# A change to a kernel

A Trainium2 kernel in Tile for eight cores. Each change is traced through the code before it is run; then its result is given, and at the end why.

## The inputs

From the reference program:

~~~python
kernel_name = 'mk_sandwich_d1_jaxref_r8_4fcaf9'
~~~

The reference program's inputs, by name, type and shape, before any split over the cores:

~~~text
L0_attn_x: bfloat16 [32, 256, 128]
L0_attn_in_proj_w: bfloat16 [128, 512]
L0_attn_conv_w: bfloat16 [256, 1, 3]
L0_attn_conv_b: bfloat16 [256]
L0_attn_x_proj_w: bfloat16 [256, 288]
L0_attn_dt_proj_w: bfloat16 [256, 256]
L0_attn_dt_proj_b: bfloat16 [256]
L0_attn_out_proj_w: bfloat16 [256, 128]
L0_attn_A_log: bfloat16 [256, 16]
L0_attn_D_param: bfloat16 [256]
L0_ffn_gate_w: bfloat16 [16, 128]
L0_ffn_Wg: bfloat16 [16, 256, 128]
L0_ffn_Wu: bfloat16 [16, 256, 128]
L0_ffn_Wd: bfloat16 [16, 128, 256]
L0_ffn_Ws_g: bfloat16 [256, 128]
L0_ffn_Ws_u: bfloat16 [256, 128]
L0_ffn_Ws_d: bfloat16 [128, 256]
~~~

## The kernel

This version passes the check below.

~~~python
import numpy as np
import ml_dtypes
from concourse import mybir
import concourse.bass as bass
A = mybir.AluOpType
F = mybir.ActivationFunctionType
X = mybir.AxisListType.X
BF = mybir.dt.bfloat16
F32 = mybir.dt.float32
U32 = mybir.dt.uint32
def input_shard_spec():
    return {"L0_attn_x": (("core_a", "core_b", "hbm"), None, None)}
def kernel(tc, ins, outs):
    nc = tc.nc
    out = outs[0]
    I = {k.replace("L0_attn_", "").replace("L0_ffn_", ""): v for k, v in ins.items()}
    bf = ml_dtypes.bfloat16
    eye = np.eye(128, dtype=np.float32)
    cb_np = np.zeros((128, 128 + 32), np.float32)
    cb_np[:, :128] = eye
    cb_np[:, 128:160] = np.arange(1, 33)[None, :]
    const_b = nc.inline_tensor(cb_np.astype(bf), name="const_b")
    cf_np = np.zeros((128, 128 + 8 + 4 + 4), np.float32)
    cf_np[:, 140:144] = -0.5
    cf_np[:, :128] = eye
    cf_np[:, 128:136] = (np.arange(128)[:, None] % 8 == np.arange(8)[None])
    cf_np[:, 136:140] = (np.arange(128)[:, None] // 32 == np.arange(4)[None])
    const_f = nc.inline_tensor(cf_np, name="const_f")
    with tc.sbuf_pool(name="w", bufs=1) as wp, \
            tc.sbuf_pool(name="a", bufs=2) as ap_, \
            tc.sbuf_pool(name="po", bufs=1) as po, \
            tc.sbuf_pool(name="sc", bufs=3) as sp, \
            tc.psum_pool(name="rep", bufs=2) as prep_, \
            tc.psum_pool(name="yp", bufs=1) as pyp, \
            tc.psum_pool(name="mi", bufs=3) as pm:
        V, S, G, T = nc.vector, nc.scalar, nc.gpsimd, nc.tensor
        xall = wp.tile([128, 8, 128], BF, name="xall")
        xv = I["x"].rearrange("b (p s) d -> p b (s d)", s=2)
        xw = xall[:].rearrange("p (b s) d -> p b (s d)", s=2)
        nc.sync.dma_start(out=xw[:, 0:2], in_=xv[:, 0:2])
        cw = wp.tile([128, 256, 3], BF, name="cw")
        nc.scalar.dma_start(out=cw[:].rearrange("p c k -> p (c k)"),
                          in_=I["conv_w"].rearrange("c o k -> o (c k)").to_broadcast([128, 768]))
        win = wp.tile([128, 512], BF, name="win")
        nc.scalar.dma_start(out=win[:], in_=I["in_proj_w"][:, :])
        alog = wp.tile([128, 2, 16], BF, name="alog")
        nc.sync.dma_start(out=alog[:], in_=I["A_log"].rearrange("(k p) n -> p k n", p=128))
        cb = wp.tile([128, 160], BF, name="cb")
        nc.sync.dma_start(out=cb[:], in_=const_b[:, :])
        cf = wp.tile([128, 144], F32, name="cf")
        nc.scalar.dma_start(out=cf[:], in_=const_f[:, :])
        wx = wp.tile([128, 2, 288], BF, name="wx")
        nc.sync.dma_start(out=wx[:], in_=I["x_proj_w"].rearrange("(k p) n -> p k n", p=128))
        wdt = wp.tile([128, 2, 256], BF, name="wdt")
        nc.sync.dma_start(out=wdt[:], in_=I["dt_proj_w"].rearrange("(k p) n -> p k n", p=128))
        cbr = wp.tile([1, 256], BF, name="cbr")
        nc.scalar.dma_start(out=cbr[:], in_=I["conv_b"].rearrange("(o c) -> o c", o=1))
        vecs = wp.tile([128, 2, 2], BF, name="vecs")
        with nc.allow_non_contiguous_dma(reason="tiny"):
            for i, k in enumerate(("dt_proj_b", "D_param")):
                nc.sync.dma_start(out=vecs[:, i, :], in_=I[k].rearrange("(k p) -> p k", p=128))
        wxT = wp.tile([128, 2, 256], BF, name="wxT")
        nc.sync.dma_start_transpose(out=wxT[:], in_=I["x_proj_w"][:, 0:256])
        nc.sync.dma_start(out=xw[:, 2:4], in_=xv[:, 2:4])
        wobd = wp.tile([128, 8, 4, 128], BF, name="wobd")
        wgT = wp.tile([128, 16, 256], BF, name="wgT")
        wuT = wp.tile([128, 16, 256], BF, name="wuT")
        wdT = wp.tile([128, 2, 16, 128], BF, name="wdT")
        wsT = wp.tile([128, 2, 256], BF, name="wsT")
        wsd = wp.tile([128, 2, 128], BF, name="wsd")
        gwT = wp.tile([128, 16], BF, name="gwT")
        G.memset(wobd[:].rearrange("p a b c -> p (a b c)").bitcast(F32), 0.0)
        def late_loads(after):
            for w_ in (wgT, wuT, wdT):
                S.copy(w_[0:1, 0, 0:1] if w_ is not wdT else w_[0:1, 0, 0, 0:1], after)
            for j in range(4):
                nc.sync.dma_start(out=wobd[32 * j:32 * j + 32, :, j, :],
                                  in_=I["out_proj_w"].rearrange("(g e) m -> g e m", e=8))
            nc.sync.dma_start_transpose(out=gwT[:], in_=I["gate_w"][:, :])
            nc.sync.dma_start_transpose(out=wsT[:, 0, :], in_=I["Ws_g"][:, :])
            nc.sync.dma_start_transpose(out=wsT[:, 1, :], in_=I["Ws_u"][:, :])
            nc.sync.dma_start_transpose(out=wsd[:], in_=I["Ws_d"][:, :])
            nc.sync.dma_start_transpose(out=wgT[:].rearrange("p e f -> p (e f)"), in_=I["Wg"].rearrange("e f d -> (e f) d"))
            nc.sync.dma_start_transpose(out=wuT[:].rearrange("p e f -> p (e f)"), in_=I["Wu"].rearrange("e f d -> (e f) d"))
            nc.sync.dma_start_transpose(out=wdT[:].rearrange("p k e m -> p k (e m)"), in_=I["Wd"].rearrange("e f d -> (e f) d"))
        idb = cb[:, 0:128]
        iota = cb[:, 128:160]
        idf = cf[:, 0:128]
        mask8 = cf[:, 128:136]
        mask4 = cf[:, 136:140]
        neghalf = cf[:, 140:144]
        ones = wp.tile([1, 512], BF, name="ones")
        G.memset(ones[:], 1.0)
        ones32 = wp.tile([32, 256], BF, name="ones32")
        G.memset(ones32[:], 1.0)
        NQ, TC = 4, 64
        NT = 256 // TC
        das = [wp.tile([128, 8, 2, TC + 1], F32, name=f"da{i}") for i in range(3)]
        bbs = [wp.tile([128, 8, 2, TC + 1], BF, name=f"bb{i}") for i in range(3)]
        for i in range(3):
            G.memset(das[i][:, :, :, 0:1], 0.0)
            G.memset(bbs[i][:, :, :, 0:1], 0.0)
        dscr = [[nc.dram_tensor(f"dscr{hb}{k}", [NT, 8, 16, 2 * TC], BF) for k in range(2)] for hb in range(2)]
        def ln_stats(srcs, n, eps=1e-5):
            st = ap_.tile([128, n, 6], F32, name="st")
            mv = ap_.tile([128, n, 2], F32, name="mv")
            for i, s_ in enumerate(srcs):
                V.bn_stats(out=st[:, i, :], in_=s_)
            for i in range(n):
                V.bn_aggr(out=mv[:, i, :], in_=st[:, i, :])
            rs = ap_.tile([128, n], F32, name="rs")
            V.tensor_scalar(rs[:], mv[:, :, 1], eps, None, A.add)
            G.tensor_tensor(rs[:], rs[:], neghalf[:, :n], A.pow)
            return mv, rs
        def nmr(mv, rs):
            nm = ap_.tile([128, 4], F32, name="nm")
            V.scalar_tensor_tensor(nm[:], mv[:, :, 0], -1.0, rs[:], A.mult, A.mult)
            return nm
        def norm(dst, src, mv, rs, i, nm=None):
            if nm is not None and i % 2:
                S.activation(dst, src, F.Identity, bias=nm[:, i:i + 1], scale=rs[:, i:i + 1])
            else:
                V.tensor_scalar(dst, src, mv[:, i, 0:1], rs[:, i:i + 1], A.subtract, A.mult)
        def ln1(hb, fill=None):
            xs = [xall[:, 4 * hb + j, :] for j in range(4)]
            mv, rs = ln_stats(xs, 4)
            if fill:
                fill()
            yield
            D = Ds[hb]
            xn = ap_.tile([128, 4, 128], BF, name="xn")
            xnT = ap_.tile([128, 2, 258], BF, name="xnT")
            G.memset(xnT[:, :, 0:258:257], 0.0)
            ps = pm.tile([128, 4, 128], BF, name="m")
            for j in range(4):
                norm(xn[:, j, :], xs[j], mv, rs, j)
                T.transpose(ps[:, j, :], xn[:, j, :], idb)
            S.copy(xnT[:, :, 1:257].rearrange("p b (t s) -> p b s t", s=2), ps[:].rearrange("p (b s) t -> p b s t", b=2))
            D["xnT"] = xnT
            yield
        Ds = [{}, {}]
        aneg = wp.tile([128, 2, 16], F32, name="aneg")
        winh = wp.tile([128, 512], BF, name="winh")
        wk = wp.tile([128, 3, 256], BF, name="wk")
        def prep_conv():
            V.tensor_scalar(aneg[:], alog[:], 75.0, None, A.min)
            S.activation(aneg[:], aneg[:], F.Exp)
            V.tensor_scalar(winh[:], win[:], 0.5, None, A.mult)
            for k in range(3):
                V.tensor_tensor(wk[:, k, :], winh[:, 0:256], cw[:, :, k], A.mult)
            V.tensor_scalar(cbr[:], cbr[:], 0.5, None, A.mult)
        def pre_a(hb, prep=None):
            D = Ds[hb]
            xnT = D["xnT"]
            u = D["u"] = ap_.tile([128, 2, 512], BF, name="u")
            for m in range(2):
                ps = pm.tile([128, 512], F32, name="m")
                for k in range(3):
                    T.matmul(ps[:], lhsT=wk[:, k, 128 * m:128 * m + 128], rhs=xnT[:, :, k:k + 256],
                             start=(k == 0), stop=False)
                T.matmul(ps[:], lhsT=cbr[:, 128 * m:128 * m + 128], rhs=ones[:], start=False, stop=True)
                t_ = sp.tile([128, 512], BF, name="t_")
                S.activation(t_[:], ps[:], F.Tanh)
                V.scalar_tensor_tensor(u[:, m, :], t_[:], 1.0, ps[:], A.add, A.mult)
            yield
            dt_ = D["dt"] = ap_.tile([128, 2, 512], BF, name="dt_")
            for m in range(2):
                ps = pm.tile([128, 512], F32, name="m")
                for k in range(2):
                    T.matmul(ps[:], lhsT=w2[:, k, 128 * m:128 * m + 128], rhs=u[:, k, :], start=(k == 0), stop=(k == 1))
                S.activation(dt_[:, m, :], ps[:], F.Softplus, bias=vf[:, 0, m:m + 1])
            yield
            bc = [D.setdefault("br", ap_.tile([128, 512], BF, name="br")), D.setdefault("cr", ap_.tile([128, 512], BF, name="cr"))]
            def bcr(s_):
                ps = pm.tile([128, 512], F32, name="m")
                for k in range(2):
                    T.matmul(ps[:], lhsT=wbr[:, k, s_].rearrange("p n e -> p (n e)"), rhs=u[:, k, :],
                             start=(k == 0), stop=(k == 1))
                (V.tensor_copy if hb == 0 else S.copy)(bc[s_][:], ps[:])
            bcr(0)
            dtu = D["dtu"] = ap_.tile([128, 2, NT, 2, TC], BF, name="dtu")
            for k in range(2):
                V.tensor_tensor(dtu[:, k].rearrange("p h b t -> p b h t"),
                                dt_[:, k, :].rearrange("p (b h t) -> p b h t", b=2, h=NT),
                                u[:, k, :].rearrange("p (b h t) -> p b h t", b=2, h=NT), A.mult)
            for th in range(NT):
                for k in range(2):
                    if (hb, th, k) != (0, 0, 0):
                        nc.sync.dma_start(out=dscr[hb][k][th].rearrange("e g t -> g e t"),
                                          in_=dtu[:, k, th].rearrange("p b t -> p (b t)"))
            if prep:
                prep()
            yield
            bcr(1)
            yield
        def pre_g(hb):
            D = Ds[hb]
            gs = D["gs"] = ap_.tile([128, 8, 128], BF, name="gs")
            for q in range(2):
                ps = pm.tile([128, 4, 128], F32, name="m")
                for e in range(4):
                    for j in range(4):
                        T.matmul(ps[32 * j:32 * j + 32, e, :], lhsT=winh[:, 256 + 4 * q + e:512:8],
                                 rhs=D["xnT"][:, j // 2, 1 + j % 2:257 + j % 2:2],
                                 start=True, stop=True, tile_position=(0, 32 * j))
                t_ = sp.tile([128, 4, 128], BF, name="t_")
                S.activation(t_[:], ps[:], F.Tanh)
                yield
                V.scalar_tensor_tensor(gs[:, 4 * q:4 * q + 4, :], t_[:], 1.0, ps[:], A.add, A.mult)
        def pre_c(hb):
            D = Ds[hb]
            cbk = D["cbk"] = ap_.tile([128, 8, 512], BF, name="cbk", bufs=1)
            for e in range(8):
                S.activation(cbk[:, e, :], D["cr"][:], F.Copy, scale=mask8[:, e:e + 1])
                if e % 4 == 3:
                    yield
        last_b = [None]
        hh = {}
        def prep(n):
            hb, th, q = n // 16, n // 4 % 4, n % 4
            D = Ds[hb]
            if q == 0:
                hh[hb, th] = ap_.tile([128, 32, 2, TC + 1], BF, name="h")
            k, g0 = q // 2, 8 * (q % 2)
            if q % 2 == 0:
                ur = D["ur", k] = ap_.tile([128, 16, 2, TC], BF, name="urd", bufs=3)
                if n != 0:
                    nc.sync.dma_start(out=ur[:].rearrange("p g b t -> p g (b t)"),
                                      in_=dscr[hb][k][th:th + 1].to_broadcast([16, 8, 16, 2 * TC]))
            urv = D["ur", k][:, g0:g0 + 8]
            brv = D["br"][:].rearrange("p (b h t) -> p b h t", b=2, h=NT)[:, None, :, th, :].to_broadcast([128, 8, 2, TC])
            da, b_ = das[n % 3], bbs[n % 3]
            ps = prep_.tile([128, 8, 2, TC], F32, name="r")
            for i in range(8):
                T.matmul(ps[:, i], lhsT=selA[:, k, g0 + i].rearrange("p n e -> p (n e)"),
                         rhs=D["dt"][:, k, :].rearrange("p (b h t) -> p b h t", b=2, h=NT)[:, :, th, :],
                         start=True, stop=True)
            def ex():
                S.activation(da[:, :, :, 1:TC + 1], ps[:], F.Exp)
            if n != 1:
                ex()
            if n < 2:
                ps2 = prep_.tile([128, 8, 2, TC], F32, name="r")
                for i in range(8):
                    T.matmul(ps2[:, i], lhsT=selU[:, g0 + i].rearrange("p n e -> p (n e)"), rhs=D["dtu"][:, k, th],
                             start=True, stop=True)
                (V.tensor_copy if n == 0 else S.copy)(urv, ps2[:])
                if n == 1:
                    ex()
            if th > 0:
                S.copy(b_[:, :, :, 0:1], hh[hb, th - 1][:, 8 * q:8 * q + 8, :, TC:TC + 1])
            elif hb == 1 and q < 3:
                G.memset(b_[:, :, :, 0:1], 0.0)
            last_b[0] = (V if n == 0 else G).tensor_tensor(b_[:, :, :, 1:TC + 1], urv, brv, A.mult)
        def run(n):
            hb, th, q = n // 16, n // 4 % 4, n % 4
            V.tensor_tensor_scan(hh[hb, th][:, 8 * q:8 * q + 8].rearrange("p g b t -> p (g b t)"),
                                 das[n % 3][:].rearrange("p g b t -> p (g b t)"),
                                 bbs[n % 3][:].rearrange("p g b t -> p (g b t)"), 0.0, A.mult, A.add)
        vf = wp.tile([128, 2, 2], F32, name="vf")
        anb = wp.tile([128, 2, 16], BF, name="anb")
        idv = idb.rearrange("p (g e) -> p g e", e=8)
        selU = wp.tile([128, 16, 16, 8], BF, name="selU")
        selA = wp.tile([128, 2, 16, 16, 8], BF, name="selA")
        selD = wp.tile([128, 2, 8, 32], BF, name="selD")
        wbr = wp.tile([128, 2, 2, 16, 8], BF, name="wbr")
        w2 = wp.tile([128, 2, 256], BF, name="w2")
        G.memset(selD[:], 0.0)
        G.tensor_copy(selU[:], idv[:, :, None, :].to_broadcast([128, 16, 16, 8]))
        def prep_w():
            V.tensor_scalar(anb[:], aneg[:], -1.0, None, A.mult)
            for k in range(2):
                for g in range(0, 16, 8):
                    G.tensor_tensor(selA[:, k, g:g + 8], idv[:, g:g + 8, None, :].to_broadcast([128, 8, 16, 8]),
                                    anb[:, k, None, :, None].to_broadcast([128, 8, 16, 8]), A.mult)
            ps = pm.tile([128, 2, 256], F32, name="m")
            for m in range(2):
                for k in range(2):
                    T.matmul(ps[:, m, :], lhsT=wxT[:, k, 128 * m:128 * m + 128], rhs=wdt[:, k, :],
                             start=(k == 0), stop=(k == 1))
            V.tensor_copy(w2[:], ps[:])
            for k in range(2):
                V.tensor_copy(wbr[:, k], wx[:, k, 256:288].rearrange("p (s n) -> p s n", s=2)[:, :, :, None]
                              .to_broadcast([128, 2, 16, 8]))
            V.tensor_copy(vf[:], vecs[:])
            for k in range(2):
                V.tensor_scalar(selD[:, k, :, 16 * k:16 * k + 16], idb.rearrange("p (g e) -> p e g", e=8),
                                vf[:, 1, k:k + 1], None, A.mult)
        def contract(hb, th):
            D, h = Ds[hb], hh[hb, th]
            cbk, u = D["cbk"], D["u"]
            R = TC // 2
            if th == 0:
                D["gy"] = po.tile([128, 8, NT, R], BF, name="gy")
            y = pyp.tile([128, R, 8], F32, name="y")
            for e in range(8):
                for k in range(2):
                    for j in range(4):
                        c = 256 * (j // 2) + TC * th + j % 2
                        T.matmul(y[32 * j:32 * j + 32, :, e], lhsT=selD[:, k, e, :],
                                 rhs=u[:, k, c:c + TC - 1:2], start=(e == 0 and k == 0), stop=False,
                                 tile_position=(0, 32 * j), skip_group_check=True)
            for r in range(R):
                for j in range(4):
                    b, t = j // 2, 2 * r + j % 2
                    T.matmul(y[32 * j:32 * j + 32, r, :], lhsT=h[:, :, b, 1 + t],
                             rhs=cbk[:, :, 256 * b + TC * th + t], start=False, stop=True,
                             tile_position=(0, 32 * j), skip_group_check=True)
            yield
            V.tensor_tensor(D["gy"][:, :, th, :], y[:].rearrange("p t e -> p e t"),
                            D["gs"][:, :, R * th:R * th + R], A.mult)
        def post(hb):
            D = Ds[hb]
            def PS(shape, dt=F32, big=False):
                return prep_.tile(shape, dt, name="r") if hb and big else pm.tile(shape, dt, name="m")
            def PT(name, shape, dt=BF, bufs=2):
                return po.tile(shape, dt, name=name, bufs=bufs)
            gy = D["gy"]
            o = PS([128, 4, 128], F32, True)
            for e in range(8):
                T.matmul(o[:].rearrange("p j m -> p (j m)"), lhsT=gy[:, e].rearrange("p h t -> p (h t)"),
                         rhs=wobd[:, e].rearrange("p j m -> p (j m)"), start=(e == 0), stop=(e == 7))
            yield
            mv, rs = ln_stats([o[:, j, :] for j in range(4)], 4)
            yield
            x1 = PT("x1", [128, 4, 128], F32)
            xm = PT("xm", [128, 4, 128], F32)
            nm = nmr(mv, rs)
            for j in range(4):
                if j < 2:
                    V.tensor_scalar(xm[:, j, :], xall[:, 4 * hb + j, :], nm[:, j:j + 1], None, A.add)
                else:
                    S.activation(xm[:, j, :], xall[:, 4 * hb + j, :], F.Identity, bias=nm[:, j:j + 1])
            for j in range(4):
                V.scalar_tensor_tensor(x1[:, j, :], o[:, j, :], rs[:, j:j + 1], xm[:, j, :], A.mult, A.add)
            mv, rs = ln_stats([x1[:, j, :] for j in range(4)], 4)
            yield
            xn = PT("xn2", [128, 4, 128])
            xT = PT("xT2", [128, 4, 128])
            ps = PS([128, 4, 128], BF)
            nm = nmr(mv, rs)
            for j in range(4):
                norm(xn[:, j, :], x1[:, j, :], mv, rs, j, nm)
            for j in (0, 2, 1, 3):
                T.transpose(ps[:, j, :], xn[:, j, :], idb)
            S.copy(xT[:], ps[:])
            lg = PS([128, 4, 16])
            for j in range(4):
                T.matmul(lg[:, j, :], lhsT=xT[:, j, :], rhs=gwT[:], start=True, stop=True)
            yield
            mx = PT("mx", [128, 4], F32)
            V.tensor_reduce(mx[:], lg[:], axis=X, op=A.max)
            sc = PT("sc", [128, 4, 16], F32)
            V.tensor_tensor(sc[:], lg[:], mx[:, :, None].to_broadcast([128, 4, 16]), A.subtract)
            S.activation(sc[:], sc[:], F.Exp)
            hsh = PT("hsh", [128, 2, 512])
            def shared():
                for f in range(2):
                    pg = PS([128, 512], F32, True)
                    pu = PS([128, 512])
                    for i, p_ in ((0, pg), (1, pu)):
                        T.matmul(p_[:], lhsT=wsT[:, i, 128 * f:128 * f + 128], rhs=xT[:].rearrange("p j t -> p (j t)"),
                                 start=True, stop=True)
                    ge = sp.tile([128, 512], BF, name="ge")
                    S.activation(ge[:], pg[:], F.Gelu)
                    if hb:
                        up = sp.tile([128, 512], BF, name="t_")
                        S.copy(up[:], pu[:])
                        G.tensor_tensor(hsh[:, f, :], ge[:], up[:], A.mult)
                    else:
                        V.tensor_tensor(hsh[:, f, :], ge[:], pu[:], A.mult)
            yield
            sm = PT("sm", [128, 4], F32)
            V.tensor_reduce(sm[:], sc[:], axis=X, op=A.add)
            V.reciprocal(sm[:], sm[:])
            scr = PT("scr", [128, 2, 2, 16], F32)
            V.tensor_tensor(scr[:].rearrange("p s b e -> p b s e"), sc[:].rearrange("p (b s) e -> p b s e", b=2),
                            sm[:].rearrange("p (b s) -> p b s", b=2)[:, :, :, None].to_broadcast([128, 2, 2, 16]), A.mult)
            cur = PS([32, 128, 2])
            for s_ in range(2):
                T.transpose(cur[:, :, s_], scr[:, s_].rearrange("p b e -> p (b e)"), idf)
            cur = cur[:].rearrange("p t s -> p (t s)")
            scb = PT("scb", [128, 2, 2, 16])
            S.copy(scb[:], scr[:])
            if hb:
                shared()
            yield
            for r in range(4):
                m8 = PT("m8", [32, 8], F32)
                V.max(m8[:], cur)
                nx = PT("tk", [32, 256], F32)
                V.match_replace(nx[:], m8[:], cur, -1.0)
                cur = nx[:]
            pick = PT("tk", [32, 256], F32)
            V.tensor_scalar(pick[:], cur, 0.0, None, A.is_lt)
            pos = PT("tk", [32, 256], F32)
            V.tensor_tensor_scan(pos[:], ones32[:], pick[:], 0.0, A.mult, A.add)
            slot = PT("slot", [32, 256], BF)
            V.tensor_tensor(slot[:], pos[:], pick[:], A.mult)
            ps = PS([128, 2, 2, 16], BF)
            for s_ in range(2):
                T.transpose(ps[:, s_].rearrange("p b e -> p (b e)"), slot[:, s_:256:2], idb[:32, :32])
            yield
            slt = PT("slt", [128, 2, 2, 16])
            V.tensor_copy(slt[:], ps[:])
            P = PT("P", [128, 2, 2, 16, 32], bufs=1)
            xg = PT("xg", [128, 16, 2, 32], bufs=1)
            pt = PT("pt", [128, 8, 2, 128], bufs=1)
            gps = []
            for b in range(2):
                V.tensor_tensor(P[:, b], slt[:, :, b, :, None].to_broadcast([128, 2, 16, 32]),
                                iota[:, None, None, :].to_broadcast([128, 2, 16, 32]), A.is_equal)
                ps = PS([128, 512])
                for s_ in range(2):
                    T.matmul(ps[:], lhsT=xn[:, 2 * b + s_, :], rhs=P[:, b, s_].rearrange("p e c -> p (e c)"),
                             start=(s_ == 0), stop=(s_ == 1))
                gps.append(ps)
            for b in range(2):
                (S.copy if b == 0 else V.tensor_copy)(xg[:, :, b, :], gps[b][:].rearrange("p (e c) -> p e c", c=32))
            fo = pyp.tile([128, 4, 128], F32, name="y") if hb else None
            if not hb:
                yield
                shared()
            def fo_shared():
                for j in range(4):
                    for f in range(2):
                        T.matmul(fo[:, j, :], lhsT=hsh[:, f, 128 * j:128 * j + 128], rhs=wsd[:, f, :],
                                 start=(f == 0 and j == 0), stop=False, skip_group_check=True)
            wps = [None]
            def turn(b):
                ps = PS([128, 4, 2, 128], BF)
                for eg in range(4):
                    for s_ in range(2):
                        T.transpose(ps[:, eg, s_, :], P[:, b, s_, 4 * eg:4 * eg + 4].rearrange("p e c -> p (e c)"), idb)
                S.copy(pt[:, 4 * b:4 * b + 4], ps[:])
            def weigh():
                wps = PS([128, 8, 4])
                for b in range(2):
                    for eg in range(4):
                        for s_ in range(2):
                            T.matmul(wps[:, 4 * b + eg, :], lhsT=P[:, b, s_, 4 * eg:4 * eg + 4].rearrange("p e c -> p (e c)"),
                                     rhs=scb[:, s_, b, 4 * eg:4 * eg + 4], start=(s_ == 0), stop=(s_ == 1))
                wm = PT("wm", [128, 8, 4], F32)
                V.tensor_tensor(wm[:], wps[:], mask4[:, None, :].to_broadcast([128, 8, 4]), A.mult)
                iw = PT("iw", [128, 8], F32)
                V.tensor_reduce(iw[:], wm[:], axis=X, op=A.add)
                return iw
            hs = PT("hs", [128, 16, 2, 64], bufs=1)
            for eg in range(4):
                pg = PS([128, 4, 2, 64], F32, True)
                pu = PS([128, 4, 2, 64])
                for w_, p_ in ((wgT, pg), (wuT, pu)):
                    for e4 in range(4):
                        for f in range(2):
                            T.matmul(p_[:, e4, f, :], lhsT=w_[:, 4 * eg + e4, 128 * f:128 * f + 128],
                                     rhs=xg[:, 4 * eg + e4].rearrange("p b c -> p (b c)"), start=True, stop=True)
                ge = sp.tile([128, 4, 2, 64], BF, name="ge")
                S.activation(ge[:], pg[:], F.Gelu)
                if eg % 2:
                    turn(eg // 2)
                if eg == 2:
                    iw = weigh()
                if eg == 2 and hb:
                    fo_shared()
                if eg == 0 and not hb:
                    yield
                V.tensor_tensor(hs[:, 4 * eg:4 * eg + 4], ge[:], pu[:], A.mult)
            eo = PT("eo", [128, 8, 128], bufs=1)
            eps = []
            for b in range(2):
                ps = PS([128, 4, 128])
                for eg in range(4):
                    for f in range(2):
                        for e4 in range(4):
                            T.matmul(ps[32 * e4:32 * e4 + 32, eg, :], lhsT=hs[:, 4 * eg + e4, f, 32 * b:32 * b + 32],
                                     rhs=wdT[:, f, 4 * eg + e4, :], start=(f == 0), stop=(f == 1),
                                     tile_position=(0, 32 * e4), skip_group_check=True)
                eps.append(ps)
            yield
            for b in range(2):
                if b == 0 or not hb:
                    V.tensor_tensor(eo[:, 4 * b:4 * b + 4, :], eps[b][:],
                                    iw[:, 4 * b:4 * b + 4, None].to_broadcast([128, 4, 128]), A.mult)
                else:
                    for eg in range(4):
                        S.activation(eo[:, 4 + eg, :], eps[b][:, eg, :], F.Copy, scale=iw[:, 4 + eg:5 + eg])
            if not hb:
                fo = PS([128, 4, 128])
                fo_shared()
            for j in range(4):
                for eg in range(4):
                    T.matmul(fo[:, j, :], lhsT=pt[:, 4 * (j // 2) + eg, j % 2, :],
                             rhs=eo[:, 4 * (j // 2) + eg, :], start=False, stop=(eg == 3), skip_group_check=True)
            yield
            mv, rs = ln_stats([fo[:, j, :] for j in range(4)], 4)
            yield
            nm = nmr(mv, rs)
            mine = D["mine"] = PT("mine", [128, 4, 128])
            xm = PT("xm", [128, 4, 128], F32)
            for j in range(4):
                if j < 2:
                    S.activation(xm[:, j, :], x1[:, j, :], F.Identity, bias=nm[:, j:j + 1])
                else:
                    V.tensor_scalar(xm[:, j, :], x1[:, j, :], nm[:, j:j + 1], None, A.add)
            for j in (2, 3, 0, 1):
                V.scalar_tensor_tensor(mine[:, j, :], fo[:, j, :], rs[:, j:j + 1], xm[:, j, :], A.mult, A.add)
        def send(hb, mine):
            every = po.tile([128, 8, 512], BF, name="every")
            with tc.collective(replica_groups=[list(range(8))], shared_outs=[every[:]], sems=1) as cc:
                (recv,) = cc.sems
                cc.remote_dma_broadcast_einops(every[:], mine[:].rearrange("p j m -> p (j m)"), remote_sem=recv,
                                               repeat="R p f -> S p R f")
                cc.wait_inc(recv, 16, acquire=[every[:]])
            ov = out.rearrange("(r b) (p s) d -> p r b (s d)", r=8, s=2)
            for bb in range(2):
                (nc.sync if bb == 0 else nc.scalar).dma_start(
                    out=ov[:, :, 2 * hb + bb], in_=every[:, :, 256 * bb:256 * bb + 256])
        def go(*gens):
            for g_ in gens:
                for _ in g_:
                    pass
        def chain(*fs):
            for f_ in fs:
                g_ = f_()
                if g_ is not None:
                    yield from g_
                yield
        def cc(hb, th):
            return lambda: contract(hb, th)
        EN = {mybir.EngineType.DVE, mybir.EngineType.PE, mybir.EngineType.Activation}
        with tc.manual_schedule(engines=EN):
            go(ln1(0, prep_conv))
            prep_w()
            go(pre_a(0, lambda: prep(0)))
            prep(1)
            prep(2)
            side = {}
            def at(n, g_):
                side.setdefault(n, []).append(g_)
            at(0, pre_c(0))
            at(2, pre_g(0))
            at(4, contract(0, 0))
            at(5, chain(lambda: late_loads(hh[0, 0][0:1, 0, 0, 1:2])))
            at(6, ln1(1))
            at(8, contract(0, 1))
            at(9, pre_a(1))
            at(12, contract(0, 2))
            at(13, pre_g(1))
            at(16, chain(cc(0, 3), lambda: pre_c(1), lambda: post(0)))
            at(20, contract(1, 0))
            at(24, contract(1, 1))
            at(28, contract(1, 2))
            live = []
            for n in range(32):
                run(n)
                if n + 3 < 32:
                    prep(n + 3)
                live += side.pop(n, [])
                live = [g_ for g_ in live if next(g_, live) is not live]
            tc.hold_ready_signals([list(range(8))], last_b[0].ins)
            go(*live)
            go(contract(1, 3))
            send(0, Ds[0]["mine"])
            go(post(1))
            send(1, Ds[1]["mine"])
~~~

## The check

Each version is built for the chip and then run in the instruction-level simulator with its race detector on. The run must end, and the outputs must be finite and agree with the reference within bounds. A version can fail by a data race, a semaphore race, a deadlock, NaN or inf, wrong values, a read of memory that it has not written, or a refusal by the build. The simulator fills memory that was never written with NaN and refuses most reads of bytes that still belong to an earlier tile. Tile gives a tile its slot at its first write; tiles of one tag take their slots in the order in which the code first writes them, while other ready work may be reordered; a deadlock over slots is found when the kernel is built.

## Change 1, to the kernel above

~~~diff
--- before.py
+++ after.py
@@ -62,27 +62,34 @@
         wxT = wp.tile([128, 2, 256], BF, name="wxT")
         nc.sync.dma_start_transpose(out=wxT[:], in_=I["x_proj_w"][:, 0:256])
         nc.sync.dma_start(out=xw[:, 2:4], in_=xv[:, 2:4])
-        wobd = wp.tile([128, 8, 4, 128], BF, name="wobd")
+        wob = wp.tile([128, 8, 128], BF, name="wob")
         wgT = wp.tile([128, 16, 256], BF, name="wgT")
         wuT = wp.tile([128, 16, 256], BF, name="wuT")
         wdT = wp.tile([128, 2, 16, 128], BF, name="wdT")
         wsT = wp.tile([128, 2, 256], BF, name="wsT")
         wsd = wp.tile([128, 2, 128], BF, name="wsd")
         gwT = wp.tile([128, 16], BF, name="gwT")
-        G.memset(wobd[:].rearrange("p a b c -> p (a b c)").bitcast(F32), 0.0)
-        def late_loads(after):
-            for w_ in (wgT, wuT, wdT):
-                S.copy(w_[0:1, 0, 0:1] if w_ is not wdT else w_[0:1, 0, 0, 0:1], after)
-            for j in range(4):
-                nc.sync.dma_start(out=wobd[32 * j:32 * j + 32, :, j, :],
+        def small_loads():
+            for j in range(4):
+                nc.sync.dma_start(out=wob[32 * j:32 * j + 32],
                                   in_=I["out_proj_w"].rearrange("(g e) m -> g e m", e=8))
             nc.sync.dma_start_transpose(out=gwT[:], in_=I["gate_w"][:, :])
             nc.sync.dma_start_transpose(out=wsT[:, 0, :], in_=I["Ws_g"][:, :])
             nc.sync.dma_start_transpose(out=wsT[:, 1, :], in_=I["Ws_u"][:, :])
             nc.sync.dma_start_transpose(out=wsd[:], in_=I["Ws_d"][:, :])
-            nc.sync.dma_start_transpose(out=wgT[:].rearrange("p e f -> p (e f)"), in_=I["Wg"].rearrange("e f d -> (e f) d"))
-            nc.sync.dma_start_transpose(out=wuT[:].rearrange("p e f -> p (e f)"), in_=I["Wu"].rearrange("e f d -> (e f) d"))
-            nc.sync.dma_start_transpose(out=wdT[:].rearrange("p k e m -> p k (e m)"), in_=I["Wd"].rearrange("e f d -> (e f) d"))
+        def big_load(i, after):
+            hf, e0 = i // 3, 8 * (i // 3)
+            if i % 3 < 2:
+                w_ = (wgT, wuT)[i % 3]
+                S.copy(w_[0:1, e0, 0:1], after)
+                nc.sync.dma_start_transpose(out=w_[:, e0:e0 + 8].rearrange("p e f -> p (e f)"),
+                                            in_=I[("Wg", "Wu")[i % 3]][e0:e0 + 8].rearrange("e f d -> (e f) d"))
+            else:
+                S.copy(wdT[0:1, 0, e0, 0:1], after)
+                for k in range(2):
+                    nc.sync.dma_start_transpose(
+                        out=wdT[:, k, e0:e0 + 8].rearrange("p e m -> p (e m)"),
+                        in_=I["Wd"][e0:e0 + 8].rearrange("e f d -> (e f) d")[:, 128 * k:128 * k + 128])
         idb = cb[:, 0:128]
         iota = cb[:, 128:160]
         idf = cf[:, 0:128]
@@ -153,6 +160,7 @@
             D = Ds[hb]
             xnT = D["xnT"]
             u = D["u"] = ap_.tile([128, 2, 512], BF, name="u")
+            us = []
             for m in range(2):
                 ps = pm.tile([128, 512], F32, name="m")
                 for k in range(3):
@@ -161,8 +169,12 @@
                 T.matmul(ps[:], lhsT=cbr[:, 128 * m:128 * m + 128], rhs=ones[:], start=False, stop=True)
                 t_ = sp.tile([128, 512], BF, name="t_")
                 S.activation(t_[:], ps[:], F.Tanh)
-                V.scalar_tensor_tensor(u[:, m, :], t_[:], 1.0, ps[:], A.add, A.mult)
-            yield
+                us.append((t_, ps))
+            yield
+            if hb:
+                yield
+            for m in range(2):
+                V.scalar_tensor_tensor(u[:, m, :], us[m][0][:], 1.0, us[m][1][:], A.add, A.mult)
             dt_ = D["dt"] = ap_.tile([128, 2, 512], BF, name="dt_")
             for m in range(2):
                 ps = pm.tile([128, 512], F32, name="m")
@@ -170,6 +182,8 @@
                     T.matmul(ps[:], lhsT=w2[:, k, 128 * m:128 * m + 128], rhs=u[:, k, :], start=(k == 0), stop=(k == 1))
                 S.activation(dt_[:, m, :], ps[:], F.Softplus, bias=vf[:, 0, m:m + 1])
             yield
+            if hb:
+                yield
             bc = [D.setdefault("br", ap_.tile([128, 512], BF, name="br")), D.setdefault("cr", ap_.tile([128, 512], BF, name="cr"))]
             def bcr(s_):
                 ps = pm.tile([128, 512], F32, name="m")
@@ -209,7 +223,7 @@
                 V.scalar_tensor_tensor(gs[:, 4 * q:4 * q + 4, :], t_[:], 1.0, ps[:], A.add, A.mult)
         def pre_c(hb):
             D = Ds[hb]
-            cbk = D["cbk"] = ap_.tile([128, 8, 512], BF, name="cbk", bufs=1)
+            cbk = D["cbk"] = ap_.tile([128, 8, 512], BF, name="cbk")
             for e in range(8):
                 S.activation(cbk[:, e, :], D["cr"][:], F.Copy, scale=mask8[:, e:e + 1])
                 if e % 4 == 3:
@@ -307,6 +321,7 @@
                              rhs=cbk[:, :, 256 * b + TC * th + t], start=False, stop=True,
                              tile_position=(0, 32 * j), skip_group_check=True)
             yield
+            yield
             V.tensor_tensor(D["gy"][:, :, th, :], y[:].rearrange("p t e -> p e t"),
                             D["gs"][:, :, R * th:R * th + R], A.mult)
         def post(hb):
@@ -318,8 +333,11 @@
             gy = D["gy"]
             o = PS([128, 4, 128], F32, True)
             for e in range(8):
-                T.matmul(o[:].rearrange("p j m -> p (j m)"), lhsT=gy[:, e].rearrange("p h t -> p (h t)"),
-                         rhs=wobd[:, e].rearrange("p j m -> p (j m)"), start=(e == 0), stop=(e == 7))
+                for j in range(4):
+                    T.matmul(o[:, j, :], lhsT=gy[32 * j:32 * j + 32, e].rearrange("p h t -> p (h t)"),
+                             rhs=wob[32 * j:32 * j + 32, e, :], start=(e == 0 and j == 0), stop=(e == 7),
+                             tile_position=(32 * j, 0), skip_group_check=True)
+            yield
             yield
             mv, rs = ln_stats([o[:, j, :] for j in range(4)], 4)
             yield
@@ -347,6 +365,7 @@
             lg = PS([128, 4, 16])
             for j in range(4):
                 T.matmul(lg[:, j, :], lhsT=xT[:, j, :], rhs=gwT[:], start=True, stop=True)
+            yield
             yield
             mx = PT("mx", [128, 4], F32)
             V.tensor_reduce(mx[:], lg[:], axis=X, op=A.max)
@@ -456,7 +475,7 @@
                                      rhs=xg[:, 4 * eg + e4].rearrange("p b c -> p (b c)"), start=True, stop=True)
                 ge = sp.tile([128, 4, 2, 64], BF, name="ge")
                 S.activation(ge[:], pg[:], F.Gelu)
-                if eg % 2:
+                if eg in (0, 2):
                     turn(eg // 2)
                 if eg == 2:
                     iw = weigh()
@@ -538,15 +557,18 @@
             def at(n, g_):
                 side.setdefault(n, []).append(g_)
             at(0, pre_c(0))
+            at(1, chain(small_loads))
             at(2, pre_g(0))
             at(4, contract(0, 0))
-            at(5, chain(lambda: late_loads(hh[0, 0][0:1, 0, 0, 1:2])))
-            at(6, ln1(1))
+            at(5, ln1(1))
+            for i in range(6):
+                at(6 + i, chain(lambda i=i: big_load(i, hh[0, 0][0:1, i, 0, 1:2] if i < 2 else hh[0, 1][0:1, i, 0, 1:2])))
+            at(7, pre_a(1))
             at(8, contract(0, 1))
-            at(9, pre_a(1))
             at(12, contract(0, 2))
-            at(13, pre_g(1))
-            at(16, chain(cc(0, 3), lambda: pre_c(1), lambda: post(0)))
+            at(12, pre_g(1))
+            at(13, pre_c(1))
+            at(16, chain(cc(0, 3), lambda: post(0)))
             at(20, contract(1, 0))
             at(24, contract(1, 1))
             at(28, contract(1, 2))
~~~

### Trace

1. Hunks in order.
 - Weights: `wobd` [128,8,4,128] with its memset becomes `wob` [128,8,128]. `late_loads` splits into `small_loads` and six `big_load`s over wgT, wuT and wdT.
 - `pre_a`: two "m" PSUM tiles and two "t_" tiles now live across yields; hb=1 gets extra yields.
 - `cbk`: bufs 1 to 2.
 - `contract`: one more yield while "y" is held.
 - `post`: the out-projection becomes 32 matmuls at `tile_position=(32 * j, 0)` into `o`; two extra yields; `turn` moves to eg 0 and 2.
 - Schedule: ln1(1) at 5, pre_a(1) at 7, pre_g(1) at 12, pre_c(1) at 13, small loads at 1, big loads at 6 to 11.

2. Is `wob` wholly written? Four DMAs fill `wob[32*j:32*j+32]` with [32,8,128] from `out_proj_w` viewed g=32, e=8. All 128 partitions are covered, so no memset is needed. `small_loads` returns None and `chain` accepts that. It runs at n=1, and the first read of `wob` is in post(0).

3. Do the big loads cover everything?
 - i=0,3 fill wgT experts 0–7 and 8–15; i=1,4 do the same for wuT; i=2,5 for wdT, each with k=0,1.
 - For Wd, the old form put column 128k+p of row (e,m) at wdT[p,k,(e m)]. The new one transposes [1024,128] from columns 128k to 128k+128 into `wdT[:, k, e0:e0+8]`, giving the same elements.
 - The `S.copy` into each destination's first element precedes its DMA, a tracked write after write. `i=i` binds each trip.

4. Does `after` read a dead h tile? "h" has two slots.
 - i=0,1 run at n=6,7 and read hh[0,0]; hh[0,2] takes that slot only at its first write, run(8).
 - i=2..5 run at n=8..11 and read hh[0,1] at g=2..5, written by run(4). hh[0,3] is first written by run(12).
 - Every read is earlier in code than the overwrite, so it closes.

5. Can pre_a deadlock on three "m" slots?
 - pre_a(0) runs alone: two slots held, then both `scalar_tensor_tensor`s free them before the dt matmuls.
 - pre_a(1): n=7 writes two tiles, n=8 is idle, n=9 reads them and issues dt, n=10 is idle, n=11 does bcr(0) and the dscr writes, n=12 does bcr(1).
 - ln1(1) used its "m" at n=6 and copied it out there. At n=8 only contract (pool yp) and big_load run. pre_g(0) ended at n=4.
 - At n=12 bcr(1) and pre_g(1)'s first tile need two slots. "t_" has three slots and pre_a holds two. No cycle appears.

6. Is hb=1 data ready for its readers? prep(16) is called at n=13, after br and dscr at n=11. pre_c(1) starts at n=13, after `cr` at n=12. pre_g(1) needs xnT, made at n=6. Each producer comes first.

7. "y" and "gy", one slot each. contract(0,3) spans n=16–18, post(0) starts at n=19, contract(1,0) spans 20–22, contract(1,1) 24–26 and contract(1,2) 28–30. The new gy is first written at n=22, after post(0) read the old one at n=19. The added yield never makes two "y" tiles overlap.

8. Space: wob saves 6144 bytes per partition and the second cbk adds 8192, a net growth of 2048. Adding the pools gives about 75,904 (w) + 70,336 (a) + 50,176 (po) + 6,144 (sc) = 202,560 bytes, against about 208 KiB. That leaves over 10 KB.

9. `turn` at eg 0 and 2. For hb=0, eg=2 asks for pg, pu, ps and wps: four tiles in three slots. wps can take pg's slot, since `S.activation(ge[:], pg[:], F.Gelu)` is issued earlier and needs only pg. For hb=1, pg sits in the rep pool, leaving pu, ps and wps. `pt[:, 4*b:4*b+4]` with b = 0 and 1 is still fully written before the fo matmuls. It closes.

10. Out-projection, values.
 - For j, lhsT is gy[32j:32j+32, e], K=32 and M=128; rhs is wob[32j:32j+32, e, :]. The block-diagonal zeros of the old form picked exactly this product, so the sum over e is the same.
 - Start is set only at e=0, j=0. It clears the written bits of the whole 2 KiB bank over four quadrants. j=1..3 at e=0 find clear bits and overwrite, and e=1..7 add. The accumulation flags are right.
 - Operands start at 0, 32, 64 and 96, and the output starts at partition 0, matching (32j, 0).

11. Out-projection, concurrency: may these matmuls write `o` together?
 - `o = PS([128, 4, 128], F32, True)` is 4·128·4 = 2048 bytes, exactly one bank. Every matmul writes all 128 partitions, so all four quadrants.
 - At e=0, j=0 uses array rows 0–31 and columns 0–127 of the bank; j=1 uses rows 32–63 and columns 128–255; j=2 and j=3 follow. At e=1 the sequence begins again, and the same at e=7: 31 consecutive pairs, each on different row tiles.
 - The Trainium skill's TensorE page has matmuls on distinct row groups run concurrently, starting about 4 ns apart. Being in order in start and end does not separate their writes.
 - The Trainium skill's PSUM page says different row tiles cannot access one bank at the same time, that the hardware does not arbitrate, and that software must order them. Disjoint columns of a bank × quadrant do not help, and at 4 or more fp32 columns the collision error was measured. Here there are 128 columns.

12. Does anything order those pairs? All 32 are on PE, so there is only queue order and no semaphore wait between neighbours. Tile's bank tracking gives two TensorE instructions queue order only, which does not cover row tiles sharing a bank. `skip_group_check=True` adds no wait, and the `yield` comes after the loop. The other tiled matmuls (contract, pre_g, eps) use (0, 32j): different column tiles writing different quadrants, which is allowed. So the suspicion stands for `o` alone, in both post(0) and post(1).

13. Weighing: the loads, slots, yields and space all close. The one fault is the four row tiles writing one bank with nothing between them, met first when post(0) runs after n=19. It occurs on every schedule, since the 32 matmuls are adjacent on PE. The numbers themselves would be right if the writes were serialised, so the remaining doubt is whether the checker flags this pair. The forecast is a PSUM bank conflict reported as a race.

Verdict before the run: it fails with a data race (chance of passing: 17 in 100).

### Result

The version failed with a data race.

~~~text
concourse.bass_interp.WorkerRaceCondition: Worker process crashed during simulation: 1 (exit code 1), 2 (exit code 1), 3 (exit code 1), 4 (exit code 1), 5 (exit code 1), 6 (exit code 1), 7 (exit code 1), 8 (exit code 1)
Worker 1 raised bass_rust.PsumBankConflict: PSUM bank conflict (core 0): PE WRITE(m_1583) and the earlier PE WRITE(m_1583) both use PSUM bank 5, partitions 0-31, and nothing orders them: the earlier instruction is PE instruction #2154 and engine PE is only synchronized with PE instructions through #2120. PSUM collision: two Tensor Engine matmuls from different row tiles (stationary operands at SBUF partitions 0 and 32, tiling mode 32x128) write the same PSUM bank quadrant (partitions 0-127 and 0-127) without ordering. The PE array runs different row tiles of one tiling mode concurrently; on tr [cut]
Prior Instruction I-1584 :  PE Matmult wait:S[DMAHW5_88]>=32 out=[dt.float32@m_1583_set:[[512, 128], [1, 128]]] in=[dt.bfloat16@wob_139_set:[[1024, 32], [1, 128]], dt.bfloat16@gy_455_set:[[1024, 32], [1, 128]]] start_tensor_calc=True stop_tensor_calc=False tile_size=(32, 128) tile_position=(0, 0) ldweights=False  layer=timed_kernel
Current Instruction I-1585 :  PE Matmult wait:S[DMAHW6_88]>=32 out=[dt.float32@m_1583_set+128:[[512, 128], [1, 128]]] in=[dt.bfloat16@wob_139_set+32768:[[1024, 32], [1, 128]], dt.bfloat16@gy_455_set+32768:[[1024, 32], [1, 128]]] start_tensor_calc=False stop_tensor_calc=False tile_size=(32, 128) tile_position=(32, 0) ldweights=False  layer=timed_kernel
Prior Instruction Traceback:
File "kernel.py", line 581, in kernel
live = [g_ for g_ in live if next(g_, live) is not live]
File "kernel.py", line 545, in chain
yield from g_
File "kernel.py", line 337, in post
T.matmul(o[:, j, :], lhsT=gy[32 * j:32 * j + 32, e].rearrange("p h t -> p 
~~~

## Trying a fix

Steps 11 and 12 name it: I-1584 at tile_position (0, 0) and I-1585 at (32, 0) write m_1583, PSUM bank 5; PE is synchronized only through #2120, before earlier writer #2154. In this patch each row tile gets its own slot, and every reuse waits for an evacuation.

~~~diff
--- before.py
+++ after.py
@@ -332,10 +332,12 @@
                 return po.tile(shape, dt, name=name, bufs=bufs)
             gy = D["gy"]
-            o = PS([128, 4, 128], F32, True)
-            for e in range(8):
-                for j in range(4):
-                    T.matmul(o[:, j, :], lhsT=gy[32 * j:32 * j + 32, e].rearrange("p h t -> p (h t)"),
-                             rhs=wob[32 * j:32 * j + 32, e, :], start=(e == 0 and j == 0), stop=(e == 7),
-                             tile_position=(32 * j, 0), skip_group_check=True)
+            o = PT("o", [128, 4, 128], F32, bufs=1)
+            for j in range(4):
+                oj = PS([128, 128])
+                for e in range(8):
+                    T.matmul(oj[:], lhsT=gy[32 * j:32 * j + 32, e].rearrange("p h t -> p (h t)"),
+                             rhs=wob[32 * j:32 * j + 32, e, :], start=(e == 0), stop=(e == 7),
+                             tile_position=(32 * j, 0))
+                S.copy(o[:, j, :], oj[:])
             yield
             yield
~~~

Each row tile sums eight matmuls in its own bank. The fourth takes a slot only after a ScalarE copy has read its earlier tile, which orders PE behind that write. Only one undrained tile is requested per trip, so three slots suffice. The SBUF copy adds 2,048 bytes, about 204,608 of about 212,800 by step 8's total. Values stay fp32. A second fault in the new schedule, hidden behind this one, is the main remaining risk. Chance of passing: 82 in 100.

The patched version passed the check.

The pass covers `post(0)` and `post(1)`; the patched version was not run on a chip. The patch cures the fault: three "m" slots take `j` = 0 to 2, and the fourth tile waits for a ScalarE copy. It gives up most row-tile overlap, since eight matmuls of one `j` now run in succession, and adds 2,048 bytes per partition in all, and four copies in each `post`. `wob` and the new schedule stay.

## Why change 1 failed

The rule comes from the message and from the Trainium skill's PSUM page: software must order matmuls from different row tiles that write one PSUM bank. Before the change, block-diagonal `wobd` gave one K=128 matmul per `e`, hence a single row tile.

A chip would be harmed: the page measured the collision error at 4 or more fp32 columns on one bank × quadrant, and each write here has 128. This kernel was not run on one.

The trace in hindsight. The forecast was right, and by the true cause: steps 11 and 12 decided it.

Step 3 is false in "The `S.copy` into each destination's first element precedes its DMA": there are six copies and eight transposes, and the two `k=1` pieces of `wdT` get no copy, since it writes only `wdT[0:1, 0, e0, 0:1]`. That is harmless to the values.

Step 12's "no semaphore wait between neighbours" holds as to order, which is what the step asks, though not as a count of waits: I-1585 carries `wait:S[DMAHW6_88]>=32`, a wait for a DMA, which does not order it after I-1584.

Step 8's total, 202,560 bytes, recounts. The result settles step 13's doubt: the checker does flag this pair. The failing run stopped before the conflict in post(1).

To carry over. When matmuls run on different row tiles (`tile_position=(32 * j, 0)`), check that each row tile writes its own PSUM bank, or that a bank's next row tile waits until the earlier one's write is complete, for instance by waiting for a read of its result; disjoint columns of one bank and PE queue order do not keep the writes apart.
